# A change to a kernel

A Trainium2 kernel in Tile. Each change is traced through the code before it is run; then its result is given, and at the end why.

## The kernel

This version passes the check below.

~~~python
from contextlib import ExitStack
import concourse.bass as bass
import concourse.tile as tile
from concourse import mybir
from concourse.masks import make_identity
from concourse._compat import with_exitstack
F32 = mybir.dt.float32
AF = mybir.ActivationFunctionType
ALU = mybir.AluOpType
AX = mybir.AxisListType
PSUM = bass.MemoryType.PSUM
P = 128
EPS = 1e-5
@with_exitstack
def kernel_body(
    ctx: ExitStack,
    tc: tile.TileContext,
    x: bass.AP,
    ctx_in: bass.AP,
    g_xattn: bass.AP,
    g_ffn: bass.AP,
    ln_gamma: bass.AP,
    ln_beta: bass.AP,
    w_q: bass.AP,
    w_kv: bass.AP,
    w_out: bass.AP,
    b_out: bass.AP,
    gate: bass.AP,
    gate_w: bass.AP,
    gate_b: bass.AP,
    expert_w: bass.AP,
    expert_b: bass.AP,
    out: bass.AP,
):
    nc = tc.nc
    B, S, D = x.shape
    SK = ctx_in.shape[1]
    INNER = w_q.shape[1]
    DH = 64
    H = INNER // DH
    NPAIR = H // 2
    NC = D // P
    NE = expert_w.shape[0]
    NG = gate_w.shape[0]
    KM = 64
    SL = 16
    KR = SK - KM
    assert 0 < KR < SL and NPAIR * P == INNER and NPAIR == 8
    MAIN = H * KM
    REST = H * SL
    COLS = MAIN + REST
    NKC = COLS // P
    ONE = MAIN + KR
    ONE_PAIR = 0
    TPB = S // P
    NT = B * TPB
    SCALE = DH ** -0.5
    xf = x.flatten_outer_dims().rearrange("(t p) d -> t p d", p=P)
    of = out.flatten_outer_dims().rearrange("(t p) d -> t p d", p=P)
    const = ctx.enter_context(tc.tile_pool(name="const", bufs=1))
    ps_s = ctx.enter_context(tc.tile_pool(name="ps_s", bufs=1, space=PSUM))
    ps_t = ctx.enter_context(tc.tile_pool(name="ps_t", bufs=2, space=PSUM))
    ps_m = ctx.enter_context(tc.tile_pool(name="ps_m", bufs=3, space=PSUM))
    def tr_tile(name):
        return ps_t.tile([P, 4, P], F32, tag="tr", name=name)
    def mm_tile(name):
        return ps_m.tile([P, 512], F32, tag="mm", name=name)
    ident = const.tile([P, P], F32, name="ident")
    make_identity(nc, ident)
    eps_t = const.tile([P, 1], F32, name="eps_t")
    nc.gpsimd.memset(eps_t, EPS)
    revidx = const.tile([P, NG], F32, name="revidx")
    for e in range(NG):
        nc.gpsimd.memset(revidx[:, e : e + 1], float(NG - e))
    onehot = const.tile([P, 2 * SL], F32, name="onehot")
    nc.gpsimd.memset(onehot, 0.0)
    nc.gpsimd.memset(onehot[0:1, KR : KR + 1], 1.0)
    attn = const.tile([P, COLS], F32, name="attn")
    nc.gpsimd.memset(attn[:, MAIN:], 0.0)
    nc.gpsimd.memset(attn[:, ONE : ONE + 1], 1.0)
    blk = const.tile([P, NPAIR, P + 2 * SL], F32, name="blk")
    nc.gpsimd.memset(blk, 0.0)
    gam = const.tile([P, NC], F32, name="gam")
    bet = const.tile([P, NC], F32, name="bet")
    gates = const.tile([P, 3], F32, name="gates")
    gbias = const.tile([P, NG], F32, name="gbias")
    bout = const.tile([P, D], F32, name="bout")
    nc.gpsimd.memset(bout, 0.0)
    ebias = const.tile([NE, D], F32, name="ebias")
    gwT = const.tile([P, NC, NG], F32, name="gwT")
    nc.gpsimd.dma_start(gam, ln_gamma.rearrange("(c p) -> p c", p=P))
    nc.gpsimd.dma_start(bet, ln_beta.rearrange("(c p) -> p c", p=P))
    for n, g in enumerate((g_xattn, gate, g_ffn)):
        nc.gpsimd.dma_start(gates[:, n : n + 1], g.partition_broadcast(P))
    nc.gpsimd.dma_start(gbias, gate_b.partition_broadcast(P))
    nc.gpsimd.dma_start(bout[0:1, :], b_out.unsqueeze(0))
    nc.gpsimd.dma_start(ebias, expert_b)
    tg = const.tile([P, 3], F32, name="tg")
    nc.scalar.activation(tg, gates, AF.Tanh)
    gx = const.tile([P, 1], F32, name="gx")
    nc.vector.tensor_mul(gx, tg[:, 0:1], tg[:, 1:2])
    gf = tg[:, 2:3]
    kT = const.tile([P, NPAIR, B * SK], F32, name="kT")
    vT = const.tile([P, NPAIR, B * SK], F32, name="vT")
    wqT = const.tile([P, NPAIR, D], F32, name="wqT")
    wout = const.tile([P, NPAIR, D], F32, name="wout")
    we = [const.tile([P, NC, D], F32, name=f"we{e}") for e in range(NE)]
    m_sb = const.tile([P, NC, COLS], F32, name="m_sb")
    vw = const.tile([P, NKC, D], F32, name="vw")
    with tc.tile_pool(name="setup", bufs=1) as sp, tc.tile_pool(name="wstream", bufs=4) as wsp:
        cn = sp.tile([SK, B, D], F32, name="cn")
        nc.sync.dma_start(cn, ctx_in.rearrange("b k d -> k b d"))
        cT = sp.tile([P, NC, B * SK], F32, name="cT")
        for c in range(NC):
            ptr = tr_tile(f"ctr{c}")
            for b in range(B):
                nc.tensor.transpose(
                    ptr[:, b, :SK], cn[:, b, c * P : (c + 1) * P], ident[:SK, :SK]
                )
            nc.vector.tensor_copy(
                cT[:, c, :].rearrange("p (b k) -> p b k", b=B), ptr[:, :, :SK]
            )
        for s in range(INNER // P):
            w = wsp.tile([P, NC, 2 * P], F32, tag="ws", name=f"wkv{s}")
            nc.sync.dma_start(
                w, w_kv[:, s * 2 * P : (s + 1) * 2 * P].rearrange("(c p) n -> p c n", p=P)
            )
            for half in range(2):
                j = 2 * s + half
                pk = mm_tile(f"pkv{j}")
                for c in range(NC):
                    nc.tensor.matmul(
                        pk[:, : B * SK],
                        w[:, c, half * P : (half + 1) * P],
                        cT[:, c, :],
                        start=(c == 0),
                        stop=(c == NC - 1),
                    )
                dst = kT[:, j, :] if j < NPAIR else vT[:, j - NPAIR, :]
                if half:
                    nc.vector.tensor_copy(dst, pk[:, : B * SK])
                else:
                    nc.scalar.copy(dst, pk[:, : B * SK])
        for c in range(NC):
            w = wsp.tile([P, INNER], F32, tag="ws", name=f"wq{c}")
            nc.sync.dma_start(w, w_q[c * P : (c + 1) * P, :])
            for g in range(NPAIR // 4):
                ptr = tr_tile(f"qtr{c}_{g}")
                for jj in range(4):
                    j = 4 * g + jj
                    nc.tensor.transpose(ptr[:, jj, :], w[:, j * P : (j + 1) * P], ident)
                nc.vector.tensor_copy(
                    wqT[:, 4 * g : 4 * g + 4, c * P : (c + 1) * P], ptr
                )
        nc.sync.dma_start(wout, w_out.rearrange("(j p) n -> p j n", p=P))
        gwn = sp.tile([NG, D], F32, name="gwn")
        nc.gpsimd.dma_start(gwn, gate_w)
        ptr = tr_tile("gtr")
        for c in range(NC):
            nc.tensor.transpose(
                ptr[:, c, :NG], gwn[:, c * P : (c + 1) * P], ident[:NG, :NG]
            )
        nc.vector.tensor_copy(gwT, ptr[:, :, :NG])
    work = ctx.enter_context(tc.tile_pool(name="work", bufs=2))
    small = ctx.enter_context(tc.tile_pool(name="small", bufs=3))
    def fill_blk(b, src):
        k0 = b * SK
        for hh in range(2):
            r = slice(hh * DH, (hh + 1) * DH)
            nc.gpsimd.tensor_copy(
                blk[r, :, hh * KM : (hh + 1) * KM], src[r, :, k0 : k0 + KM]
            )
            nc.gpsimd.tensor_copy(
                blk[r, :, P + hh * SL : P + hh * SL + KR], src[r, :, k0 + KM : k0 + SK]
            )
    def build_m(b):
        fill_blk(b, kT)
        for c in range(NC):
            cs = slice(c * P, (c + 1) * P)
            for q in range(2):
                pm = mm_tile(f"pm{b}_{c}_{q}")
                for jj in range(4):
                    j = 4 * q + jj
                    nc.tensor.matmul(
                        pm[:, jj * P : (jj + 1) * P],
                        wqT[:, j, cs],
                        blk[:, j, :P],
                        start=True,
                        stop=True,
                    )
                nc.scalar.copy(m_sb[:, c, q * 512 : (q + 1) * 512], pm)
            pm = mm_tile(f"pm{b}_{c}_r")
            for j in range(NPAIR):
                nc.tensor.matmul(
                    pm[:, j * 2 * SL : (j + 1) * 2 * SL],
                    wqT[:, j, cs],
                    blk[:, j, P:],
                    start=True,
                    stop=True,
                )
            nc.scalar.copy(m_sb[:, c, MAIN:], pm[:, :REST])
    def build_vw(b):
        fill_blk(b, vT)
        for j in range(NPAIR):
            pv = mm_tile(f"pv{b}_{j}")
            nc.tensor.matmul(pv, blk[:, j, :P], wout[:, j, :], start=True, stop=True)
            nc.scalar.copy(vw[:, j, :], pv)
        for q in range(2):
            pv = mm_tile(f"pvr{b}_{q}")
            for jj in range(4):
                j = 4 * q + jj
                with_bias = j == ONE_PAIR
                rows = pv[jj * 2 * SL : (jj + 1) * 2 * SL, :]
                nc.tensor.matmul(
                    rows, blk[:, j, P:], wout[:, j, :], start=True, stop=not with_bias
                )
                if with_bias:
                    nc.tensor.matmul(rows, onehot, bout, start=False, stop=True)
            nc.scalar.copy(vw[:, NPAIR + q, :], pv)
    def layernorm(dst, src, name):
        st = small.tile([P, 6], F32, tag="st", name=f"st_{name}")
        nc.vector.bn_stats(st, src)
        mv = small.tile([P, 2], F32, tag="mv", name=f"mv_{name}")
        nc.vector.bn_aggr(mv, st)
        sd = small.tile([P, 1], F32, tag="sd", name=f"sd_{name}")
        nc.scalar.activation(sd, mv[:, 1:2], AF.Sqrt, bias=eps_t)
        rs = small.tile([P, 1], F32, tag="rs", name=f"rs_{name}")
        nc.vector.reciprocal(rs, sd)
        nc.vector.tensor_scalar(dst, src, mv[:, 0:1], rs, ALU.subtract, ALU.mult)
    xs, xnTs, x1s, hTs, cws = {}, {}, {}, {}, {}
    def load_x(i):
        xt = work.tile([P, D], F32, tag="x", name=f"x_{i}", bufs=3)
        nc.sync.dma_start(xt, xf[i])
        xs[i] = xt
    def prep(i):
        y = work.tile([P, D], F32, tag="y", name=f"y_{i}", bufs=1)
        layernorm(y, xs[i], f"a{i}")
        layernorm(y, y, f"b{i}")
        ptr = tr_tile(f"xtr{i}")
        for c in range(NC):
            nc.tensor.transpose(ptr[:, c, :], y[:, c * P : (c + 1) * P], ident)
        xnT = work.tile([P, NC, P], F32, tag="xnT", name=f"xnT_{i}", bufs=1)
        for c in range(NC):
            nc.scalar.activation(
                xnT[:, c, :],
                ptr[:, c, :],
                AF.Identity,
                bias=bet[:, c : c + 1],
                scale=gam[:, c : c + 1],
            )
        xnTs[i] = xnT
    def heads(t, n0, n1, width):
        return t[:, n0:n1].rearrange("p (h k) -> p h k", k=width)
    def scores_softmax(i):
        xnT = xnTs.pop(i)
        sc = ps_s.tile([P, COLS], F32, tag="sc", name=f"sc_{i}")
        for n0 in range(0, COLS, 512):
            n1 = min(n0 + 512, COLS)
            for c in range(NC):
                nc.tensor.matmul(
                    sc[:, n0:n1],
                    xnT[:, c, :],
                    m_sb[:, c, n0:n1],
                    start=(c == 0),
                    stop=(c == NC - 1),
                )
        s_main, a_main = heads(sc, 0, MAIN, KM), heads(attn, 0, MAIN, KM)
        s_rest = heads(sc, MAIN, COLS, SL)[:, :, :KR]
        a_rest = heads(attn, MAIN, COLS, SL)[:, :, :KR]
        mx = small.tile([P, H], F32, tag="mx", name=f"mx_{i}")
        mr = small.tile([P, H], F32, tag="mr", name=f"mr_{i}")
        nc.vector.tensor_reduce(mx, s_main, AX.X, ALU.max)
        nc.vector.tensor_reduce(mr, s_rest, AX.X, ALU.max)
        nc.vector.tensor_tensor(mx, mx, mr, ALU.max)
        for a, s, w in ((a_main, s_main, KM), (a_rest, s_rest, KR)):
            nc.vector.tensor_tensor(
                a, s, mx.unsqueeze(2).to_broadcast([P, H, w]), ALU.subtract
            )
            nc.scalar.activation(a, a, AF.Exp, scale=SCALE)
        sm = small.tile([P, H], F32, tag="sm", name=f"sm_{i}")
        sr = small.tile([P, H], F32, tag="sr", name=f"sr_{i}")
        nc.vector.tensor_reduce(sm, a_main, AX.X, ALU.add)
        nc.vector.tensor_reduce(sr, a_rest, AX.X, ALU.add)
        nc.vector.tensor_tensor(sm, sm, sr, ALU.add)
        ri = small.tile([P, H], F32, tag="ri", name=f"ri_{i}")
        nc.vector.reciprocal(ri, sm)
        for a, w in ((a_main, KM), (a_rest, KR)):
            nc.vector.tensor_tensor(
                a, a, ri.unsqueeze(2).to_broadcast([P, H, w]), ALU.mult
            )
    def attend(i):
        aTs = []
        for k0 in range(0, NKC, 4):
            n = min(4, NKC - k0)
            ptr = tr_tile(f"atr{i}_{k0}")
            for k in range(n):
                nc.tensor.transpose(
                    ptr[:, k, :], attn[:, (k0 + k) * P : (k0 + k + 1) * P], ident
                )
            aT = work.tile([P, 4, P], F32, tag="aT", name=f"aT_{i}_{k0}", bufs=3)
            nc.scalar.copy(aT[:, :n, :], ptr[:, :n, :])
            aTs.append(aT)
        po = mm_tile(f"po{i}")
        for k in range(NKC):
            nc.tensor.matmul(
                po, aTs[k // 4][:, k % 4, :], vw[:, k, :], start=(k == 0), stop=(k == NKC - 1)
            )
        x1 = work.tile([P, D], F32, tag="x1", name=f"x1_{i}", bufs=3)
        nc.vector.scalar_tensor_tensor(x1, po, gx, xs.pop(i), ALU.mult, ALU.add)
        x1s[i] = x1
    def norm_h(i):
        h = work.tile([P, D], F32, tag="h", name=f"h_{i}", bufs=1)
        layernorm(h, x1s[i], f"h{i}")
        ptr = tr_tile(f"htr{i}")
        for c in range(NC):
            nc.tensor.transpose(ptr[:, c, :], h[:, c * P : (c + 1) * P], ident)
        hT = work.tile([P, NC, P], F32, tag="hT", name=f"hT_{i}")
        nc.scalar.copy(hT, ptr)
        hTs[i] = hT
    def route(i):
        hT = hTs[i]
        pg = mm_tile(f"pg{i}")
        for c in range(NC):
            nc.tensor.matmul(
                pg[:, :NG], hT[:, c, :], gwT[:, c, :], start=(c == 0), stop=(c == NC - 1)
            )
        def t10(tag):
            return small.tile([P, NG], F32, tag=tag, name=f"{tag}_{i}")
        def t1(tag):
            return small.tile([P, 1], F32, tag=tag, name=f"{tag}_{i}")
        lg, p, c1, c2, s1, p2 = (t10(t) for t in ("lg", "p", "c1", "c2", "s1", "p2"))
        nm, se, rse, m1, b1, m2, b2, dn, dz, rd = (
            t1(t) for t in ("nm", "se", "rse", "m1", "b1", "m2", "b2", "dn", "dz", "rd")
        )
        nc.vector.tensor_tensor(lg, pg[:, :NG], gbias, ALU.add)
        nc.vector.tensor_reduce(nm, lg, AX.X, ALU.max, negate=True)
        nc.scalar.activation(p, lg, AF.Exp, bias=nm)
        nc.vector.tensor_reduce(se, p, AX.X, ALU.add)
        nc.vector.reciprocal(rse, se)
        nc.vector.tensor_scalar(p, p, rse, None, ALU.mult)
        nc.vector.tensor_reduce(m1, p, AX.X, ALU.max)
        nc.vector.scalar_tensor_tensor(c1, p, m1, revidx, ALU.is_equal, ALU.mult)
        nc.vector.tensor_reduce(b1, c1, AX.X, ALU.max)
        nc.vector.tensor_scalar(s1, c1, b1, None, ALU.is_equal)
        nc.vector.scalar_tensor_tensor(p2, s1, -2.0, p, ALU.mult, ALU.add)
        nc.vector.tensor_reduce(m2, p2, AX.X, ALU.max)
        nc.vector.scalar_tensor_tensor(c2, p2, m2, revidx, ALU.is_equal, ALU.mult)
        nc.vector.tensor_reduce(b2, c2, AX.X, ALU.max)
        nc.vector.scalar_tensor_tensor(s1, c2, b2, s1, ALU.is_equal, ALU.add)
        cw = small.tile([P, NE], F32, tag="cw", name=f"cw_{i}")
        nc.vector.tensor_tensor(cw, s1[:, :NE], p[:, :NE], ALU.mult)
        nc.vector.tensor_reduce(dn, cw, AX.X, ALU.add)
        nc.vector.tensor_scalar(dz, dn, 0.0, None, ALU.is_le)
        nc.vector.tensor_tensor(dn, dn, dz, ALU.add)
        nc.vector.reciprocal(rd, dn)
        nc.vector.tensor_scalar(cw, cw, rd, gf, ALU.mult, ALU.mult)
        cws[i] = cw
    def expert_bias(i):
        ptr = tr_tile(f"wtr{i}")
        nc.tensor.transpose(ptr[:NE, 0, :], cws[i], ident)
        cwT = small.tile([NE, P], F32, tag="cwT", name=f"cwT_{i}")
        nc.scalar.copy(cwT, ptr[:NE, 0, :])
        pb = mm_tile(f"pb{i}")
        nc.tensor.matmul(pb, cwT, ebias, start=True, stop=True)
        nc.vector.tensor_tensor(x1s[i], pb, x1s[i], ALU.add)
    def experts(i, es):
        for e in es:
            pe = mm_tile(f"pe{i}_{e}")
            for c in range(NC):
                nc.tensor.matmul(
                    pe, hTs[i][:, c, :], we[e][:, c, :], start=(c == 0), stop=(c == NC - 1)
                )
            nc.vector.scalar_tensor_tensor(
                x1s[i], pe, cws[i][:, e : e + 1], x1s[i], ALU.mult, ALU.add
            )
    load_x(0)
    load_x(1)
    for e in range(NE):
        nc.scalar.dma_start(we[e], expert_w[e].rearrange("(c p) n -> p c n", p=P))
    prep(0)
    build_m(0)
    build_vw(0)
    for i in range(NT + 1):
        last = i % TPB == TPB - 1 and i < NT - 1
        if i + 2 < NT:
            load_x(i + 2)
        if i < NT:
            scores_softmax(i)
            if last:
                build_m(i // TPB + 1)
        if i > 0:
            expert_bias(i - 1)
            experts(i - 1, range(NE // 2))
        if i < NT:
            attend(i)
            if last:
                build_vw(i // TPB + 1)
        if i + 1 < NT:
            prep(i + 1)
        if i < NT:
            norm_h(i)
        if i > 0:
            experts(i - 1, range(NE // 2, NE))
            nc.sync.dma_start(of[i - 1], x1s.pop(i - 1))
            hTs.pop(i - 1), cws.pop(i - 1)
        if i < NT:
            route(i)
_INS = [
    'x', 'ctx_1024', 'g_xattn', 'g_ffn', 'L0_xattn_ln_gamma', 'L0_xattn_ln_beta',
    'L0_xattn_w_q', 'L0_xattn_w_kv', 'L0_xattn_w_out', 'L0_xattn_b_out', 'L0_xattn_gate',
    'L0_ffn_gate_w', 'L0_ffn_gate_b', 'L0_ffn_expert_w', 'L0_ffn_expert_b',
]
_OUTS = [((4, 2048, 512), 'float32')]
def kernel(**inputs):
    import numpy as _np
    import concourse.bacc as _bacc
    import concourse.tile as _tile
    from concourse import mybir as _mybir
    from concourse.bass_utils import run_bass_kernel_spmd as _run
    nc = _bacc.Bacc("TRN2", target_bir_lowering=False, num_devices=1)
    arrays, args = {}, []
    for name in _INS:
        a = _np.ascontiguousarray(inputs[name])
        arrays[f"in_{name}_dram"] = a
        args.append(nc.dram_tensor(f"in_{name}_dram", a.shape, _mybir.dt.from_np(a.dtype), kind="ExternalInput").ap())
    for i, (shape, dtype) in enumerate(_OUTS):
        dt = _mybir.dt.from_np(_np.dtype(dtype))
        args.append(nc.dram_tensor(f"out_{i}_dram", shape, dt, kind="ExternalOutput").ap())
    with _tile.TileContext(nc) as tc:
        kernel_body(tc, *args)
    r = _run(nc, [arrays], core_ids=[0])
    got = tuple(r.results[0][f"out_{i}_dram"] for i in range(len(_OUTS)))
    return got[0]
~~~

## The check

Each version is built for the chip and then run in the instruction-level simulator with its race detector on. The run must end, and the outputs must be finite and agree with the reference within bounds. A version can fail by a data race, a semaphore race, a deadlock, NaN or inf, wrong values, a read of memory that it has not written, or a refusal by the build. The simulator fills memory that was never written with NaN and refuses most reads of bytes that still belong to an earlier tile. Tile gives a tile its slot at its first write; tiles of one tag take their slots in the order in which the code first writes them, while other ready work may be reordered; a deadlock over slots is found when the kernel is built.

## Change 1, to the kernel above

~~~diff
--- before.py
+++ after.py
@@ -5,10 +5,14 @@
 from concourse.masks import make_identity
 from concourse._compat import with_exitstack
 F32 = mybir.dt.float32
+BF16 = mybir.dt.bfloat16
+I32 = mybir.dt.int32
+U32 = mybir.dt.uint32
 AF = mybir.ActivationFunctionType
 ALU = mybir.AluOpType
 AX = mybir.AxisListType
 PSUM = bass.MemoryType.PSUM
+ENG = mybir.EngineType
 P = 128
 EPS = 1e-5
 @with_exitstack
@@ -42,25 +46,30 @@
     NC = D // P
     NE = expert_w.shape[0]
     NG = gate_w.shape[0]
-    KM = 64
-    SL = 16
-    KR = SK - KM
-    assert 0 < KR < SL and NPAIR * P == INNER and NPAIR == 8
-    MAIN = H * KM
-    REST = H * SL
-    COLS = MAIN + REST
-    NKC = COLS // P
-    ONE = MAIN + KR
-    ONE_PAIR = 0
+    assert NPAIR * P == INNER and NPAIR == 8
+    W2 = 2 * SK
+    COLS = H * SK
+    NKC = -(-(COLS + 1) // P)
+    KLAST = COLS + 1 - (NKC - 1) * P
+    PADC = NKC * P
     TPB = S // P
     NT = B * TPB
+    T = NT * P
     SCALE = DH ** -0.5
+    ROW = 520
+    CAP = T
+    NROWS = NE * CAP
+    BIG = 4 * NROWS
+    NS = NT + NE
+    GAP = W2 + P
     xf = x.flatten_outer_dims().rearrange("(t p) d -> t p d", p=P)
-    of = out.flatten_outer_dims().rearrange("(t p) d -> t p d", p=P)
+    of = out.flatten_outer_dims()
+    oft = of.rearrange("(t p) d -> t p d", p=P)
     const = ctx.enter_context(tc.tile_pool(name="const", bufs=1))
     ps_s = ctx.enter_context(tc.tile_pool(name="ps_s", bufs=1, space=PSUM))
     ps_t = ctx.enter_context(tc.tile_pool(name="ps_t", bufs=2, space=PSUM))
     ps_m = ctx.enter_context(tc.tile_pool(name="ps_m", bufs=3, space=PSUM))
+    hb = [tc.dram_tile([NROWS, ROW], F32, name=f"hb{k}") for k in range(2)]
     def tr_tile(name):
         return ps_t.tile([P, 4, P], F32, tag="tr", name=name)
     def mm_tile(name):
@@ -69,24 +78,42 @@
     make_identity(nc, ident)
     eps_t = const.tile([P, 1], F32, name="eps_t")
     nc.gpsimd.memset(eps_t, EPS)
-    revidx = const.tile([P, NG], F32, name="revidx")
-    for e in range(NG):
-        nc.gpsimd.memset(revidx[:, e : e + 1], float(NG - e))
-    onehot = const.tile([P, 2 * SL], F32, name="onehot")
+    ones_b = const.tile([P, P], BF16, name="ones_b")
+    nc.gpsimd.memset(ones_b, 1.0)
+    upper = const.tile([P, P], BF16, name="upper")
+    nc.gpsimd.memset(upper, 1.0)
+    nc.gpsimd.affine_select(
+        upper, upper, pattern=[[1, P]], compare_op=ALU.is_gt, fill=0.0,
+        base=0, channel_multiplier=-1,
+    )
+    iota_e = const.tile([P, NG], F32, name="iota_e")
+    nc.gpsimd.iota(iota_e, [[1, NG]], base=0, channel_multiplier=0, allow_small_or_imprecise_dtypes=True)
+    rowoff = const.tile([P, 2, NG], F32, name="rowoff")
+    nc.gpsimd.memset(rowoff, float(BIG))
+    for k in range(2):
+        for e in range(NE):
+            nc.gpsimd.memset(rowoff[:, k, e : e + 1], float(e * CAP))
+    tokid = const.tile([P, NT], I32, name="tokid")
+    nc.gpsimd.iota(tokid, [[P, NT]], base=0, channel_multiplier=1)
+    onehot = const.tile([P, P], F32, name="onehot")
     nc.gpsimd.memset(onehot, 0.0)
-    nc.gpsimd.memset(onehot[0:1, KR : KR + 1], 1.0)
-    attn = const.tile([P, COLS], F32, name="attn")
-    nc.gpsimd.memset(attn[:, MAIN:], 0.0)
-    nc.gpsimd.memset(attn[:, ONE : ONE + 1], 1.0)
-    blk = const.tile([P, NPAIR, P + 2 * SL], F32, name="blk")
-    nc.gpsimd.memset(blk, 0.0)
+    nc.gpsimd.memset(onehot[0:1, KLAST - 1 : KLAST], 1.0)
+    attns = []
+    for n in range(2):
+        a = const.tile([P, COLS + 1], F32, name=f"attn{n}")
+        nc.gpsimd.memset(a[:, COLS:], 1.0)
+        attns.append(a)
+    blks = []
+    for n in range(2):
+        b = const.tile([P, NPAIR * GAP + P], F32, name=f"blk{n}")
+        nc.gpsimd.memset(b, 0.0)
+        blks.append(b)
     gam = const.tile([P, NC], F32, name="gam")
     bet = const.tile([P, NC], F32, name="bet")
     gates = const.tile([P, 3], F32, name="gates")
     gbias = const.tile([P, NG], F32, name="gbias")
     bout = const.tile([P, D], F32, name="bout")
     nc.gpsimd.memset(bout, 0.0)
-    ebias = const.tile([NE, D], F32, name="ebias")
     gwT = const.tile([P, NC, NG], F32, name="gwT")
     nc.gpsimd.dma_start(gam, ln_gamma.rearrange("(c p) -> p c", p=P))
     nc.gpsimd.dma_start(bet, ln_beta.rearrange("(c p) -> p c", p=P))
@@ -94,17 +121,23 @@
         nc.gpsimd.dma_start(gates[:, n : n + 1], g.partition_broadcast(P))
     nc.gpsimd.dma_start(gbias, gate_b.partition_broadcast(P))
     nc.gpsimd.dma_start(bout[0:1, :], b_out.unsqueeze(0))
-    nc.gpsimd.dma_start(ebias, expert_b)
     tg = const.tile([P, 3], F32, name="tg")
     nc.scalar.activation(tg, gates, AF.Tanh)
     gx = const.tile([P, 1], F32, name="gx")
     nc.vector.tensor_mul(gx, tg[:, 0:1], tg[:, 1:2])
     gf = tg[:, 2:3]
-    kT = const.tile([P, NPAIR, B * SK], F32, name="kT")
-    vT = const.tile([P, NPAIR, B * SK], F32, name="vT")
-    wqT = const.tile([P, NPAIR, D], F32, name="wqT")
-    wout = const.tile([P, NPAIR, D], F32, name="wout")
-    we = [const.tile([P, NC, D], F32, name=f"we{e}") for e in range(NE)]
+    big = const.tile([P, NE * NC * D], F32, name="big")
+    we = big.rearrange("p (e c d) -> p e c d", e=NE, c=NC)
+    o = 0
+    wqT = big[:, o : o + NPAIR * D].rearrange("p (j d) -> p j d", j=NPAIR)
+    o += NPAIR * D
+    wout = big[:, o : o + NPAIR * D].rearrange("p (j d) -> p j d", j=NPAIR)
+    o += NPAIR * D
+    kT = big[:, o : o + NPAIR * B * SK].rearrange("p (j k) -> p j k", j=NPAIR)
+    o += NPAIR * B * SK
+    vT = big[:, o : o + NPAIR * B * SK].rearrange("p (j k) -> p j k", j=NPAIR)
+    o += NPAIR * B * SK
+    assert o <= NE * NC * D
     m_sb = const.tile([P, NC, COLS], F32, name="m_sb")
     vw = const.tile([P, NKC, D], F32, name="vw")
     with tc.tile_pool(name="setup", bufs=1) as sp, tc.tile_pool(name="wstream", bufs=4) as wsp:
@@ -163,60 +196,47 @@
         nc.vector.tensor_copy(gwT, ptr[:, :, :NG])
     work = ctx.enter_context(tc.tile_pool(name="work", bufs=2))
     small = ctx.enter_context(tc.tile_pool(name="small", bufs=3))
-    def fill_blk(b, src):
-        k0 = b * SK
+    def fill_blk(blk, b, src):
+        v = blk[:, : NPAIR * GAP].rearrange("p (j g) -> p j g", j=NPAIR)
         for hh in range(2):
             r = slice(hh * DH, (hh + 1) * DH)
             nc.gpsimd.tensor_copy(
-                blk[r, :, hh * KM : (hh + 1) * KM], src[r, :, k0 : k0 + KM]
-            )
-            nc.gpsimd.tensor_copy(
-                blk[r, :, P + hh * SL : P + hh * SL + KR], src[r, :, k0 + KM : k0 + SK]
+                v[r, :, P + hh * SK : P + (hh + 1) * SK], src[r, :, b * SK : (b + 1) * SK]
             )
     def build_m(b):
-        fill_blk(b, kT)
-        for c in range(NC):
-            cs = slice(c * P, (c + 1) * P)
-            for q in range(2):
-                pm = mm_tile(f"pm{b}_{c}_{q}")
-                for jj in range(4):
-                    j = 4 * q + jj
+        blk = blks[0]
+        fill_blk(blk, b, kT)
+        for j0, j1 in ((0, 3), (3, 6), (6, 8)):
+            for c in range(NC):
+                pm = mm_tile(f"pm{b}_{c}_{j0}")
+                for j in range(j0, j1):
                     nc.tensor.matmul(
-                        pm[:, jj * P : (jj + 1) * P],
-                        wqT[:, j, cs],
-                        blk[:, j, :P],
+                        pm[:, (j - j0) * W2 : (j - j0 + 1) * W2],
+                        wqT[:, j, c * P : (c + 1) * P],
+                        blk[:, j * GAP + P : (j + 1) * GAP],
                         start=True,
                         stop=True,
                     )
-                nc.scalar.copy(m_sb[:, c, q * 512 : (q + 1) * 512], pm)
-            pm = mm_tile(f"pm{b}_{c}_r")
-            for j in range(NPAIR):
+                nc.scalar.copy(m_sb[:, c, j0 * W2 : j1 * W2], pm[:, : (j1 - j0) * W2])
+    def build_vw(b):
+        blk = blks[1]
+        fill_blk(blk, b, vT)
+        for k in range(NKC):
+            js = [j for j in range(NPAIR) if j * W2 < (k + 1) * P and (j + 1) * W2 > k * P]
+            last = k == NKC - 1
+            pv = mm_tile(f"pv{b}_{k}")
+            for n, j in enumerate(js):
+                a = j * GAP + P + k * P - j * W2
                 nc.tensor.matmul(
-                    pm[:, j * 2 * SL : (j + 1) * 2 * SL],
-                    wqT[:, j, cs],
-                    blk[:, j, P:],
-                    start=True,
-                    stop=True,
+                    pv,
+                    blk[:, a : a + P],
+                    wout[:, j, :],
+                    start=(n == 0),
+                    stop=(n == len(js) - 1 and not last),
                 )
-            nc.scalar.copy(m_sb[:, c, MAIN:], pm[:, :REST])
-    def build_vw(b):
-        fill_blk(b, vT)
-        for j in range(NPAIR):
-            pv = mm_tile(f"pv{b}_{j}")
-            nc.tensor.matmul(pv, blk[:, j, :P], wout[:, j, :], start=True, stop=True)
-            nc.scalar.copy(vw[:, j, :], pv)
-        for q in range(2):
-            pv = mm_tile(f"pvr{b}_{q}")
-            for jj in range(4):
-                j = 4 * q + jj
-                with_bias = j == ONE_PAIR
-                rows = pv[jj * 2 * SL : (jj + 1) * 2 * SL, :]
-                nc.tensor.matmul(
-                    rows, blk[:, j, P:], wout[:, j, :], start=True, stop=not with_bias
-                )
-                if with_bias:
-                    nc.tensor.matmul(rows, onehot, bout, start=False, stop=True)
-            nc.scalar.copy(vw[:, NPAIR + q, :], pv)
+            if last:
+                nc.tensor.matmul(pv, onehot, bout, start=False, stop=True)
+            nc.scalar.copy(vw[:, k, :], pv)
     def layernorm(dst, src, name):
         st = small.tile([P, 6], F32, tag="st", name=f"st_{name}")
         nc.vector.bn_stats(st, src)
@@ -227,19 +247,19 @@
         rs = small.tile([P, 1], F32, tag="rs", name=f"rs_{name}")
         nc.vector.reciprocal(rs, sd)
         nc.vector.tensor_scalar(dst, src, mv[:, 0:1], rs, ALU.subtract, ALU.mult)
-    xs, xnTs, x1s, hTs, cws = {}, {}, {}, {}, {}
+    xs, xnTs, x1s, hrs, masks = {}, {}, {}, {}, {}
     def load_x(i):
-        xt = work.tile([P, D], F32, tag="x", name=f"x_{i}", bufs=3)
+        xt = work.tile([P, D], F32, tag="x", name=f"x_{i}", bufs=4)
         nc.sync.dma_start(xt, xf[i])
         xs[i] = xt
     def prep(i):
-        y = work.tile([P, D], F32, tag="y", name=f"y_{i}", bufs=1)
+        y = work.tile([P, D], F32, tag="y", name=f"y_{i}", bufs=2)
         layernorm(y, xs[i], f"a{i}")
         layernorm(y, y, f"b{i}")
         ptr = tr_tile(f"xtr{i}")
         for c in range(NC):
             nc.tensor.transpose(ptr[:, c, :], y[:, c * P : (c + 1) * P], ident)
-        xnT = work.tile([P, NC, P], F32, tag="xnT", name=f"xnT_{i}", bufs=1)
+        xnT = work.tile([P, NC, P], F32, tag="xnT", name=f"xnT_{i}", bufs=2)
         for c in range(NC):
             nc.scalar.activation(
                 xnT[:, c, :],
@@ -249,8 +269,8 @@
                 scale=gam[:, c : c + 1],
             )
         xnTs[i] = xnT
-    def heads(t, n0, n1, width):
-        return t[:, n0:n1].rearrange("p (h k) -> p h k", k=width)
+    def heads(t):
+        return t[:, :COLS].rearrange("p (h k) -> p h k", k=SK)
     def scores_softmax(i):
         xnT = xnTs.pop(i)
         sc = ps_s.tile([P, COLS], F32, tag="sc", name=f"sc_{i}")
@@ -264,147 +284,315 @@
                     start=(c == 0),
                     stop=(c == NC - 1),
                 )
-        s_main, a_main = heads(sc, 0, MAIN, KM), heads(attn, 0, MAIN, KM)
-        s_rest = heads(sc, MAIN, COLS, SL)[:, :, :KR]
-        a_rest = heads(attn, MAIN, COLS, SL)[:, :, :KR]
+        attn = attns[i % 2]
+        s, a = heads(sc), heads(attn)
         mx = small.tile([P, H], F32, tag="mx", name=f"mx_{i}")
-        mr = small.tile([P, H], F32, tag="mr", name=f"mr_{i}")
-        nc.vector.tensor_reduce(mx, s_main, AX.X, ALU.max)
-        nc.vector.tensor_reduce(mr, s_rest, AX.X, ALU.max)
-        nc.vector.tensor_tensor(mx, mx, mr, ALU.max)
-        for a, s, w in ((a_main, s_main, KM), (a_rest, s_rest, KR)):
-            nc.vector.tensor_tensor(
-                a, s, mx.unsqueeze(2).to_broadcast([P, H, w]), ALU.subtract
-            )
-            nc.scalar.activation(a, a, AF.Exp, scale=SCALE)
+        nc.vector.tensor_reduce(mx, s, AX.X, ALU.max)
+        nc.vector.tensor_tensor(
+            a, s, mx.unsqueeze(2).to_broadcast([P, H, SK]), ALU.subtract
+        )
+        nc.scalar.activation(attn[:, :COLS], attn[:, :COLS], AF.Exp, scale=SCALE)
         sm = small.tile([P, H], F32, tag="sm", name=f"sm_{i}")
-        sr = small.tile([P, H], F32, tag="sr", name=f"sr_{i}")
-        nc.vector.tensor_reduce(sm, a_main, AX.X, ALU.add)
-        nc.vector.tensor_reduce(sr, a_rest, AX.X, ALU.add)
-        nc.vector.tensor_tensor(sm, sm, sr, ALU.add)
+        nc.vector.tensor_reduce(sm, a, AX.X, ALU.add)
         ri = small.tile([P, H], F32, tag="ri", name=f"ri_{i}")
         nc.vector.reciprocal(ri, sm)
-        for a, w in ((a_main, KM), (a_rest, KR)):
-            nc.vector.tensor_tensor(
-                a, a, ri.unsqueeze(2).to_broadcast([P, H, w]), ALU.mult
-            )
+        nc.vector.tensor_tensor(
+            a, a, ri.unsqueeze(2).to_broadcast([P, H, SK]), ALU.mult
+        )
     def attend(i):
+        attn = attns[i % 2]
         aTs = []
         for k0 in range(0, NKC, 4):
             n = min(4, NKC - k0)
             ptr = tr_tile(f"atr{i}_{k0}")
-            for k in range(n):
-                nc.tensor.transpose(
-                    ptr[:, k, :], attn[:, (k0 + k) * P : (k0 + k + 1) * P], ident
-                )
             aT = work.tile([P, 4, P], F32, tag="aT", name=f"aT_{i}_{k0}", bufs=3)
-            nc.scalar.copy(aT[:, :n, :], ptr[:, :n, :])
+            for k in range(k0, k0 + n):
+                m = KLAST if k == NKC - 1 else P
+                nc.tensor.transpose(ptr[:m, k - k0, :], attn[:, k * P : k * P + m], ident)
+            full = n if k0 + n < NKC else n - 1
+            nc.scalar.copy(aT[:, :full, :], ptr[:, :full, :])
+            if full < n:
+                nc.scalar.copy(aT[:KLAST, full, :], ptr[:KLAST, full, :])
             aTs.append(aT)
         po = mm_tile(f"po{i}")
         for k in range(NKC):
+            m = KLAST if k == NKC - 1 else P
             nc.tensor.matmul(
-                po, aTs[k // 4][:, k % 4, :], vw[:, k, :], start=(k == 0), stop=(k == NKC - 1)
+                po, aTs[k // 4][:m, k % 4, :], vw[:m, k, :], start=(k == 0), stop=(k == NKC - 1)
             )
         x1 = work.tile([P, D], F32, tag="x1", name=f"x1_{i}", bufs=3)
         nc.vector.scalar_tensor_tensor(x1, po, gx, xs.pop(i), ALU.mult, ALU.add)
-        x1s[i] = x1
-    def norm_h(i):
-        h = work.tile([P, D], F32, tag="h", name=f"h_{i}", bufs=1)
-        layernorm(h, x1s[i], f"h{i}")
+        st = nc.scalar.dma_start(oft[i], x1)
+        hr = work.tile([P, ROW], F32, tag="hr", name=f"hr_{i}", bufs=4)
+        layernorm(hr[:, :D], x1, f"h{i}")
+        hrs[i] = hr
+    def gate_logits(i):
+        hr = hrs[i]
         ptr = tr_tile(f"htr{i}")
         for c in range(NC):
-            nc.tensor.transpose(ptr[:, c, :], h[:, c * P : (c + 1) * P], ident)
-        hT = work.tile([P, NC, P], F32, tag="hT", name=f"hT_{i}")
+            nc.tensor.transpose(ptr[:, c, :], hr[:, c * P : (c + 1) * P], ident)
+        hT = work.tile([P, NC, P], F32, tag="hT", name=f"hT_{i}", bufs=3)
         nc.scalar.copy(hT, ptr)
-        hTs[i] = hT
-    def route(i):
-        hT = hTs[i]
         pg = mm_tile(f"pg{i}")
         for c in range(NC):
             nc.tensor.matmul(
                 pg[:, :NG], hT[:, c, :], gwT[:, c, :], start=(c == 0), stop=(c == NC - 1)
             )
-        def t10(tag):
-            return small.tile([P, NG], F32, tag=tag, name=f"{tag}_{i}")
-        def t1(tag):
-            return small.tile([P, 1], F32, tag=tag, name=f"{tag}_{i}")
-        lg, p, c1, c2, s1, p2 = (t10(t) for t in ("lg", "p", "c1", "c2", "s1", "p2"))
-        nm, se, rse, m1, b1, m2, b2, dn, dz, rd = (
-            t1(t) for t in ("nm", "se", "rse", "m1", "b1", "m2", "b2", "dn", "dz", "rd")
-        )
+        return pg
+    csum = [small.tile([P, 2, NG], BF16, tag="cs", name="cs_init")]
+    nc.vector.memset(csum[0], 0.0)
+    scatters = []
+    def choose(i, pg):
+        def t1(tag, n=1, dt=F32):
+            return small.tile([P, n], dt, tag=tag, name=f"{tag}_{i}")
+        lg, p, v8, w2, wk = t1("lg", NG), t1("p", NG), t1("v8", 8), t1("w2", 2), t1("wk", 2)
+        i8 = t1("i8", 8, U32)
+        nm, se, rse, dn, rd = (t1(t) for t in ("nm", "se", "rse", "dn", "rd"))
         nc.vector.tensor_tensor(lg, pg[:, :NG], gbias, ALU.add)
         nc.vector.tensor_reduce(nm, lg, AX.X, ALU.max, negate=True)
         nc.scalar.activation(p, lg, AF.Exp, bias=nm)
         nc.vector.tensor_reduce(se, p, AX.X, ALU.add)
         nc.vector.reciprocal(rse, se)
         nc.vector.tensor_scalar(p, p, rse, None, ALU.mult)
-        nc.vector.tensor_reduce(m1, p, AX.X, ALU.max)
-        nc.vector.scalar_tensor_tensor(c1, p, m1, revidx, ALU.is_equal, ALU.mult)
-        nc.vector.tensor_reduce(b1, c1, AX.X, ALU.max)
-        nc.vector.tensor_scalar(s1, c1, b1, None, ALU.is_equal)
-        nc.vector.scalar_tensor_tensor(p2, s1, -2.0, p, ALU.mult, ALU.add)
-        nc.vector.tensor_reduce(m2, p2, AX.X, ALU.max)
-        nc.vector.scalar_tensor_tensor(c2, p2, m2, revidx, ALU.is_equal, ALU.mult)
-        nc.vector.tensor_reduce(b2, c2, AX.X, ALU.max)
-        nc.vector.scalar_tensor_tensor(s1, c2, b2, s1, ALU.is_equal, ALU.add)
-        cw = small.tile([P, NE], F32, tag="cw", name=f"cw_{i}")
-        nc.vector.tensor_tensor(cw, s1[:, :NE], p[:, :NE], ALU.mult)
-        nc.vector.tensor_reduce(dn, cw, AX.X, ALU.add)
-        nc.vector.tensor_scalar(dz, dn, 0.0, None, ALU.is_le)
-        nc.vector.tensor_tensor(dn, dn, dz, ALU.add)
+        nc.vector.max(v8, p)
+        nc.vector.max_index(i8, v8, p)
+        idx = t1("idx", 2)
+        nc.vector.tensor_copy(idx, i8[:, 0:2])
+        msk = small.tile([P, 2, NG], BF16, tag="msk", name=f"msk_{i}")
+        nc.vector.tensor_tensor(
+            msk,
+            iota_e.unsqueeze(1).to_broadcast([P, 2, NG]),
+            idx.unsqueeze(2).to_broadcast([P, 2, NG]),
+            ALU.is_equal,
+        )
+        masks[i] = msk
+        nc.vector.scalar_tensor_tensor(
+            w2, idx, float(NE), v8[:, 0:2], ALU.is_lt, ALU.mult
+        )
+        nc.vector.tensor_reduce(dn, w2, AX.X, ALU.add)
+        nc.vector.scalar_tensor_tensor(dn, dn, 0.0, dn, ALU.is_le, ALU.add)
         nc.vector.reciprocal(rd, dn)
-        nc.vector.tensor_scalar(cw, cw, rd, gf, ALU.mult, ALU.mult)
-        cws[i] = cw
-    def expert_bias(i):
-        ptr = tr_tile(f"wtr{i}")
-        nc.tensor.transpose(ptr[:NE, 0, :], cws[i], ident)
-        cwT = small.tile([NE, P], F32, tag="cwT", name=f"cwT_{i}")
-        nc.scalar.copy(cwT, ptr[:NE, 0, :])
-        pb = mm_tile(f"pb{i}")
-        nc.tensor.matmul(pb, cwT, ebias, start=True, stop=True)
-        nc.vector.tensor_tensor(x1s[i], pb, x1s[i], ALU.add)
-    def experts(i, es):
-        for e in es:
-            pe = mm_tile(f"pe{i}_{e}")
-            for c in range(NC):
-                nc.tensor.matmul(
-                    pe, hTs[i][:, c, :], we[e][:, c, :], start=(c == 0), stop=(c == NC - 1)
-                )
-            nc.vector.scalar_tensor_tensor(
-                x1s[i], pe, cws[i][:, e : e + 1], x1s[i], ALU.mult, ALU.add
-            )
-    load_x(0)
-    load_x(1)
-    for e in range(NE):
-        nc.scalar.dma_start(we[e], expert_w[e].rearrange("(c p) n -> p c n", p=P))
+        hr = hrs[i]
+        nc.vector.tensor_scalar(hr[:, D : D + 2], w2, rd, gf, ALU.mult, ALU.mult)
+        nc.gpsimd.tensor_copy(hr[:, D + 2 : D + 3].bitcast(I32), tokid[:, i : i + 1])
+    def dispatch(i):
+        msk, hr = masks.pop(i), hrs.pop(i)
+        c0 = csum[0]
+        pp = mm_tile(f"pp{i}")
+        m2 = msk.rearrange("p k e -> p (k e)")
+        nc.tensor.matmul(pp[:, : 2 * NG], upper, m2, start=True, stop=False)
+        nc.tensor.matmul(
+            pp[:, : 2 * NG], ones_b, c0.rearrange("p k e -> p (k e)"), start=False, stop=True
+        )
+        c1 = small.tile([P, 2, NG], BF16, tag="cs", name=f"cs_{i}")
+        nc.vector.tensor_tensor(c1, c0, msk, ALU.add)
+        csum[0] = c1
+        pos = small.tile([P, 2, NG], F32, tag="pos", name=f"pos_{i}")
+        nc.vector.tensor_tensor(
+            pos, pp[:, : 2 * NG].rearrange("p (k e) -> p k e", k=2), rowoff, ALU.add
+        )
+        nc.vector.tensor_tensor(pos, pos, msk, ALU.mult)
+        dst = small.tile([P, 2], I32, tag="dst", name=f"dst_{i}")
+        with nc.allow_low_precision("row numbers are whole and below 2^24"):
+            nc.vector.tensor_reduce(dst, pos, AX.X, ALU.add)
+        for k in range(2):
+            ins = nc.gpsimd.indirect_dma_start(
+                out=hb[k],
+                out_offset=bass.IndirectOffsetOnAxis(ap=dst[:, k : k + 1], axis=0),
+                in_=hr[:, :],
+                in_offset=None,
+                bounds_check=NROWS - 1,
+                oob_is_err=False,
+            )
+            tc.declare_no_dep(ins.ins, group="scatter", reason="rows of one bucket differ")
+            tc.add_to_no_dep_group("scatter", ins.ins)
+    for i in range(3):
+        load_x(i)
     prep(0)
     build_m(0)
     build_vw(0)
+    scores_softmax(0)
+    prep(1)
     for i in range(NT + 1):
-        last = i % TPB == TPB - 1 and i < NT - 1
+        if i + 3 < NT:
+            load_x(i + 3)
+        if i + 1 < NT:
+            if (i + 1) % TPB == 0:
+                build_m((i + 1) // TPB)
+            scores_softmax(i + 1)
+        pg = gate_logits(i - 1) if i > 0 else None
         if i + 2 < NT:
-            load_x(i + 2)
-        if i < NT:
-            scores_softmax(i)
-            if last:
-                build_m(i // TPB + 1)
+            prep(i + 2)
         if i > 0:
-            expert_bias(i - 1)
-            experts(i - 1, range(NE // 2))
+            choose(i - 1, pg)
         if i < NT:
             attend(i)
-            if last:
-                build_vw(i // TPB + 1)
-        if i + 1 < NT:
-            prep(i + 1)
-        if i < NT:
-            norm_h(i)
+            if (i + 1) % TPB == 0 and i + 1 < NT:
+                build_vw((i + 1) // TPB)
         if i > 0:
-            experts(i - 1, range(NE // 2, NE))
-            nc.sync.dma_start(of[i - 1], x1s.pop(i - 1))
-            hTs.pop(i - 1), cws.pop(i - 1)
-        if i < NT:
-            route(i)
+            dispatch(i - 1)
+        if i == NT - TPB + 1:
+            for e in range(NE):
+                nc.sync.dma_start(we[:, e], expert_w[e].rearrange("(c p) n -> p c n", p=P))
+    pc = mm_tile("pc")
+    nc.tensor.matmul(
+        pc[:, : 2 * NG], ones_b, csum[0].rearrange("p k e -> p (k e)"), start=True, stop=True
+    )
+    ph = ctx.enter_context(tc.tile_pool(name="ph2", bufs=1))
+    eb = m_sb.rearrange("p c n -> p (c n)")[:, : NE * D].rearrange("p (e d) -> p e d", e=NE)
+    nc.sync.dma_start(eb, expert_b.partition_broadcast(P))
+    cnt = ph.tile([P, 2, NE], F32, name="cnt")
+    nc.vector.tensor_copy(
+        cnt, pc[:, : 2 * NG].rearrange("p (k e) -> p k e", k=2)[:, :, :NE]
+    )
+    it = ph.tile([P, NS], F32, name="it")
+    nc.gpsimd.iota(it, [[1, NS]], base=0, channel_multiplier=0, allow_small_or_imprecise_dtypes=True)
+    i128 = ph.tile([P, NT], F32, name="i128")
+    nc.gpsimd.iota(i128, [[P, NT]], base=0, channel_multiplier=0, allow_small_or_imprecise_dtypes=True)
+    iota_p = ph.tile([P, 1], F32, name="iota_p")
+    nc.gpsimd.iota(iota_p, [[0, 1]], base=0, channel_multiplier=1, allow_small_or_imprecise_dtypes=True)
+    cmp = ph.tile([P, NE, NT], F32, name="cmp")
+    nt = ph.tile([P, 2, NE], F32, name="nt")
+    send = ph.tile([P, 2, NE], F32, name="send")
+    for k in range(2):
+        nc.vector.tensor_tensor(
+            cmp,
+            cnt[:, k, :].unsqueeze(2).to_broadcast([P, NE, NT]),
+            i128.unsqueeze(1).to_broadcast([P, NE, NT]),
+            ALU.is_gt,
+        )
+        nc.vector.tensor_reduce(nt[:, k, :], cmp, AX.X, ALU.add)
+    nc.vector.tensor_copy(send, nt)
+    for e in range(1, NE):
+        nc.vector.tensor_tensor(
+            send[:, :, e : e + 1], send[:, :, e : e + 1], send[:, :, e - 1 : e], ALU.add
+        )
+    end = ph.tile([P, 2, NE + 1], F32, name="end")
+    nc.vector.memset(end[:, :, NE:], 0.0)
+    nc.vector.tensor_tensor(end[:, :, :NE], send, nt, ALU.subtract)
+    nc.vector.scalar_tensor_tensor(
+        end[:, :, :NE], end[:, :, :NE], float(P), cnt, ALU.mult, ALU.add
+    )
+    dend = ph.tile([P, 2, NE], F32, name="dend")
+    nc.vector.tensor_tensor(dend, end[:, :, 1:], end[:, :, :NE], ALU.subtract)
+    drow = ph.tile([P, 2, NE], F32, name="drow")
+    nc.vector.tensor_scalar(drow, nt, -float(P), float(CAP), ALU.mult, ALU.add)
+    r0 = ph.tile([P, 2, NS], I32, name="r0")
+    ei = ph.tile([P, 2, NS], I32, name="ei")
+    ok = ph.tile([P, 2, NS], I32, name="ok")
+    ge = ph.tile([P, NS, NE], F32, name="ge")
+    gm = ph.tile([P, NS, NE], F32, name="gm")
+    f1 = ph.tile([P, NS], F32, name="f1")
+    f2 = ph.tile([P, NS], F32, name="f2")
+    f3 = ph.tile([P, NS], F32, name="f3")
+    def per_tile(v):
+        return v.unsqueeze(1).to_broadcast([P, NS, NE])
+    for k in range(2):
+        nc.vector.tensor_tensor(
+            ge, it.unsqueeze(2).to_broadcast([P, NS, NE]), per_tile(send[:, k, :]), ALU.is_ge
+        )
+        nc.vector.tensor_reduce(f1, ge, AX.X, ALU.add)
+        nc.vector.tensor_scalar(ei[:, k, :], f1, float(NE - 1), None, ALU.min)
+        nc.vector.tensor_tensor(gm, ge, per_tile(drow[:, k, :]), ALU.mult)
+        nc.vector.tensor_reduce(f2, gm, AX.X, ALU.add)
+        nc.vector.scalar_tensor_tensor(f2, it, float(P), f2, ALU.mult, ALU.add)
+        nc.vector.tensor_scalar(
+            r0[:, k, :], f2, float(NROWS - P), None, ALU.min
+        )
+        nc.vector.tensor_tensor(gm, ge, per_tile(dend[:, k, :]), ALU.mult)
+        nc.vector.tensor_reduce(f3, gm, AX.X, ALU.add)
+        nc.vector.scalar_tensor_tensor(f3, it, -float(P), f3, ALU.mult, ALU.add)
+        nc.vector.tensor_scalar(f3, f3, end[:, k, 0:1], None, ALU.add)
+        nc.vector.tensor_scalar(ok[:, k, :], f3, iota_p, None, ALU.is_gt)
+    slots = [(k, s) for k in range(2) for s in range(NS)]
+    hss, toks, accs, hsTs, prev = {}, {}, {}, {}, {"ga": [], "sa": []}
+    def slot_load(n):
+        k, s = slots[n]
+        r = nc.values_load(
+            r0[0:1, k, s : s + 1],
+            engines=[ENG.SP],
+            min_val=0,
+            max_val=NROWS - P,
+            skip_runtime_bounds_check_because="the table clamps it",
+        )
+        hs = work.tile([P, ROW], F32, tag="hr", name=f"hs_{n}", bufs=4)
+        nc.sync.dma_start(hs, hb[k][bass.ds(r, P), :])
+        hss[n] = hs
+    def slot_acc(n):
+        k, s = slots[n]
+        hs = hss[n]
+        tok = small.tile([P, 1], I32, tag="tok", name=f"tok_{n}", bufs=6)
+        nc.vector.memset(tok, BIG)
+        nc.vector.copy_predicated(tok, ok[:, k, s : s + 1], hs[:, D + 2 : D + 3].bitcast(I32))
+        toks[n] = tok
+        acc = work.tile([P, D], F32, tag="x", name=f"acc_{n}", bufs=4)
+        ins = nc.gpsimd.indirect_dma_start(
+            out=acc,
+            out_offset=None,
+            in_=of,
+            in_offset=bass.IndirectOffsetOnAxis(ap=tok[:, 0:1], axis=0),
+            bounds_check=T - 1,
+            oob_is_err=False,
+        )
+        tc.declare_no_dep(ins.ins, group=f"sc{k}", reason="tokens of one pass differ")
+        tc.add_to_no_dep_group(f"ga{k}", ins.ins)
+        accs[n] = acc
+    def slot_tr(n):
+        hs = hss[n]
+        ptr = tr_tile(f"str{n}")
+        for c in range(NC):
+            nc.tensor.transpose(ptr[:, c, :], hs[:, c * P : (c + 1) * P], ident)
+        hsT = work.tile([P, NC, P], F32, tag="hT", name=f"hsT_{n}", bufs=3)
+        nc.scalar.copy(hsT, ptr)
+        hsTs[n] = hsT
+    def slot_mm(n):
+        k, s = slots[n]
+        e = nc.values_load(
+            ei[0:1, k, s : s + 1],
+            engines=[ENG.PE, ENG.DVE],
+            min_val=0,
+            max_val=NE - 1,
+            skip_runtime_bounds_check_because="the table clamps it",
+        )
+        hsT = hsTs.pop(n)
+        pe = mm_tile(f"pe{n}")
+        for c in range(NC):
+            nc.tensor.matmul(
+                pe,
+                hsT[:, c, :],
+                we[:, bass.ds(e, 1), c, :].rearrange("p e d -> p (e d)"),
+                start=(c == 0),
+                stop=(c == NC - 1),
+            )
+        hs, acc, tok = hss.pop(n), accs.pop(n), toks.pop(n)
+        t = work.tile([P, D], F32, tag="y", name=f"yb_{n}", bufs=2)
+        nc.vector.tensor_tensor(
+            t, pe, eb[:, bass.ds(e, 1), :].rearrange("p e d -> p (e d)"), ALU.add
+        )
+        nc.vector.scalar_tensor_tensor(
+            acc, t, hs[:, D + k : D + k + 1], acc, ALU.mult, ALU.add
+        )
+        ins = nc.gpsimd.indirect_dma_start(
+            out=of,
+            out_offset=bass.IndirectOffsetOnAxis(ap=tok[:, 0:1], axis=0),
+            in_=acc,
+            in_offset=None,
+            bounds_check=T - 1,
+            oob_is_err=False,
+        )
+        tc.declare_no_dep(ins.ins, group=f"sc{k}", reason="tokens of one pass differ")
+        tc.declare_no_dep(ins.ins, group=f"ga{k}", reason="tokens of one pass differ")
+        tc.add_to_no_dep_group(f"sc{k}", ins.ins)
+    N = len(slots)
+    for n in range(-3, N):
+        if 0 <= n + 3 < N:
+            slot_load(n + 3)
+        if 0 <= n + 2 < N:
+            slot_acc(n + 2)
+        if 0 <= n + 1 < N:
+            slot_tr(n + 1)
+        if n >= 0:
+            slot_mm(n)
 _INS = [
     'x', 'ctx_1024', 'g_xattn', 'g_ffn', 'L0_xattn_ln_gamma', 'L0_xattn_ln_beta',
     'L0_xattn_w_q', 'L0_xattn_w_kv', 'L0_xattn_w_out', 'L0_xattn_b_out', 'L0_xattn_gate',
~~~

### Trace

1. The hunks in order.
   - Constants: `BF16`, `I32`, `U32`, `ENG`.
   - Shapes: the 64+rest key layout becomes `COLS = H * SK`, with `NKC`, `KLAST`, `GAP`, `ROW = 520`, `CAP = T` and `BIG`.
   - DRAM: two buckets `hb[0..1]`.
   - Const pool: `upper`, `ones_b`, `iota_e`, `rowoff`, `tokid`, a wider `onehot`, two `attn`, two `blk`; `wqT`, `wout`, `kT`, `vT` and later `we` share one tile, `big`.
   - `fill_blk`, `build_m` and `build_vw` are rewritten over a gapped block.
   - Pool depths: `x` 4, `y` 2, `xnT` 2, `hT` 3, new tag `hr` 4.
   - Softmax is one part. `attend` stores x1 to the output and normalises into `hr`.
   - `gate_logits`, `choose` and `dispatch` replace dense routing with a row scatter.
   - After the loop: count tables, then slots that load bucket rows, gather output rows, multiply by a runtime-chosen expert and scatter back.

2. Dimensions. x is (4, 2048, 512), so `B=4`, `D=512`, `NC=4`, `NT=64`, `T=8192`, with `H=16`. `SK` is not printed; the old assert puts it between 65 and 79. Take 77 as a sample: `W2=154`, `COLS=1232`, `NKC=10`, `KLAST=81`, `GAP=282`. `NE` is not printed either; `assert o <= NE * NC * D` needs 13120 <= 2048·NE, which holds for 8.

3. PSUM. `sc` is 1232 fp32 = 4928 bytes, 3 banks. `ps_t` takes 2 and `ps_m` 3, together 8. `build_m` groups of 3·154 = 462 columns fit a bank. This closes.

4. SBUF for the sample sizes. The const pool is about 139 KB, of which `big` is 65536, `m_sb` 19712, `vw` 20480, `blks` 19072, `attns` about 9920. `work` is 43136, `small` about 3.2 KB, `ph2` about 10 KB. The total is near 196 KB against the about 208 KiB that the Trainium skill's SBUF page gives as usable. No overflow is seen.

5. `build_vw`: does a window leave the zero padding? For k=0, j=0 the window starts at column 128 and spans 128. For k=1, j=0 the offset is 128, so columns 256..383: 26 real columns, then gap, ending before the next block at 410. For k=1, j=1 the offset is 128-154 = -26, starting in the gap. For k=9 only j=7 qualifies: offset 74, end 7·282+128+74+128 = 2304, under 2384. `onehot` puts the bias at row 80, which matches attention column 1232, set to 1.0. Closed for the sample.

6. `attend` tail. For k0=8, n=2, `full=1`; the partial block is copied by `aT[:KLAST, full, :]` and read with `[:m]`. For `SK` up to 71, `NKC` would be 9, n=1 and `full=0`, giving an empty copy. That depends on the unprinted size and stays open.

7. Slots of the first loop. `load_x(i + 3)` needs x_{i-1}, released by `attend(i-1)` in the previous trip. `hr_i` is written in `attend(i)` and last read in `dispatch(i)` one trip later, so two of four are live. `attns[(i+1)%2]` was last read by `attend(i-1)`. `pg` is held from `gate_logits` to `choose`, with no other `mm` tile written between them. No slot cycle appears. `wk` is never written or read.

8. `big` reuse. The `we` DMAs are issued at i = 49; the last `build_m` and `build_vw` run at i = 47. Both are views of one tile, so overlaps are tracked. `eb` lies over `m_sb` after `scores_softmax(63)`. Closed.

9. Who writes `hr` before `dispatch` reads it? The tile is `[P, ROW]` = 520 columns. The writers are `layernorm(hr[:, :D], x1, ...)` for columns 0..511, `hr[:, D : D + 2]` for 512..513, and `hr[:, D + 2 : D + 3]` for 514. Nothing writes 515..519. The scatter has `in_=hr[:, :]`, all 520. Is there a memset of the tile, or a later writer? None in `attend`, `choose` or `dispatch`. So `dispatch(0)` reads 5 columns, 20 bytes on each of 128 partitions, that this tile never wrote.

10. What do those bytes hold? For hr_0 they are fresh memory, or bytes released by the `setup` and `wstream` pools, which closed before `work` opened. For hr_4 the slot was hr_0's, and the five columns were not rewritten. Either way the read is of never-written bytes or of bytes still an earlier tile's. The columns carry no meaning afterwards, but the DMA reads them all the same.

11. Routing arithmetic. `upper[p,i]` is 1 for i > p, so `pp` counts earlier tokens in the tile and `ones_b` adds earlier tiles. Per-partition counts reach at most 64, exact in bf16. Unselected dummy gates get `BIG`, past `NROWS - 1`, and are dropped. Positions stay below 2^24. Closed.

12. Slot tables. For slot it of expert e the row is it·128 + sum over earlier experts of (CAP - 128·nt) = e·CAP + 128·(it - start). `f3` telescopes to end_e - 128·it, compared with `iota_p`. Both close.

13. Further unwritten reads. `slot_load` copies all 128 rows from `hb[k][bass.ds(r, P), :]`, while an expert's last tile generally holds fewer valid rows, and spare slots hold none. Those DRAM rows have no writer. In `slot_acc`, tokens left at `BIG` are out of bounds with `oob_is_err=False`, so their `acc` rows are not filled, yet `scalar_tensor_tensor(acc, t, ..., acc, ...)` reads all 128 partitions. `acc` uses tag `x`, so those rows hold an earlier tile's data. The final scatter drops them, so valid output rows would stay clean, but the reads take place. These come after the loop, later than step 9.

14. Phase-two depth. `hs` n..n+3 are 4 live of 4, with hs_{n-1} released by `slot_mm(n-1)`. `acc` keeps 3 of 4, `hsT` 2 of 3. The no-dep groups separate passes by k, so pass 1 gathers still follow the pass 0 scatters traced before them. No cycle or clear race is seen.

15. Weighing. The arithmetic, slot order and space hold for the sample sizes. The first fault met on every schedule is `dispatch(0)`'s scatter of `hr[:, :]`, with columns 515..519 never written. The unwritten `hb` rows are a later fault of the same kind, with NaN on the way as the neighbouring outcome. The empty copy is conditional on `SK`. The forecast is a read of unwritten or earlier-tile bytes.

Verdict before the run: it reads memory that it has not written, or goes out of bounds (chance of passing: 13 in 100).

### Result

The version read memory that it had not written, or went out of bounds.

~~~text
RuntimeError: Attempt to read data for sbuf tensor hr_0_628 (id: 89) accessed memory that's potentially conflicting with
  - wq1_296 (line 178, id: 40)
~~~

## Trying a fix

Step 9 found it: `hr_0` has columns 515 to 519 unwritten, and `dispatch(0)` scatters `hr[:, :]`; the earlier owner in the message is `wq1`. Those columns need a writer. Step 13's partly gathered `acc` is also given a fill before its gather.

~~~diff
--- before.py
+++ after.py
@@ -326,4 +326,5 @@
         hr = work.tile([P, ROW], F32, tag="hr", name=f"hr_{i}", bufs=4)
         layernorm(hr[:, :D], x1, f"h{i}")
+        nc.gpsimd.memset(hr[:, D + 3 :], 0.0)
         hrs[i] = hr
     def gate_logits(i):
@@ -527,4 +528,5 @@
         toks[n] = tok
         acc = work.tile([P, D], F32, tag="x", name=f"acc_{n}", bufs=4)
+        nc.vector.memset(acc, 0.0)
         ins = nc.gpsimd.indirect_dma_start(
             out=acc,
~~~

The writers of `hr` now cover 512 + 2 + 1 + 5 = 520 columns, and every row of `acc` is written before the gather, which waits for the fill. No tile or slot is added. The main risk left is `hb`: partly filled and spare slots still load rows that no scatter wrote. NaN there should stay in rows that the final scatter drops, unless the read itself is refused. The unordered gather and scatter groups are a smaller risk. Chance of passing: 62 in 100.

The patched version produced NaN or inf.

~~~text
NonfiniteError: hb0_69 has 4680 nan elements, 7.03125%
~~~

### A second try, on top of the first

The first fault is gone: the scatters of `hr` ran, and the `hb` read that the first forecast left open now shows. The message counts 4680 NaN elements, 7.03125% of the read, so the read has 66560 = 128 · 520 elements and 4680 is 9 rows of `ROW = 520`. That is one load by `slot_load` from `hb[0]`, whose block holds 119 scattered rows. The line of the change is `nc.sync.dma_start(hs, hb[k][bass.ds(r, P), :])`: it always takes 128 rows, while `dispatch` writes only as many as tokens chose the expert. Spare slots, clamped to `NROWS - P`, read the last rows likewise. Masking after the load comes too late. Every row of both buckets needs a finite value before the scatters, whatever the counts turn out to be, so both are zero-filled bucket by bucket.

~~~diff
--- before.py
+++ after.py
@@ -79,4 +79,6 @@
     eps_t = const.tile([P, 1], F32, name="eps_t")
     nc.gpsimd.memset(eps_t, EPS)
+    zrow = const.tile([P, ROW], F32, name="zrow")
+    nc.gpsimd.memset(zrow, 0.0)
     ones_b = const.tile([P, P], BF16, name="ones_b")
     nc.gpsimd.memset(ones_b, 1.0)
@@ -410,4 +412,10 @@
     for i in range(3):
         load_x(i)
+    for k in range(2):
+        for e in range(NE):
+            nc.sync.dma_start(
+                hb[k][e * CAP : (e + 1) * CAP, :].rearrange("(p n) r -> p n r", p=P),
+                zrow.unsqueeze(1).to_broadcast([P, CAP // P, ROW]),
+            )
     prep(0)
     build_m(0)
~~~

The fills cover all `NROWS` rows of both buckets, and the fills are outside group "scatter", so the first scatter into each bucket waits for them. Tail and spare rows then load as zeros, and their tokens stay at `BIG`. `zrow` adds 2080 bytes per partition. Each fill has 64 runs per partition, far below the descriptor limit. Risks are the broadcast source of the DMA, the large transfers, and a race in the unordered groups not reached before. Chance of passing: 70 in 100.

The patched version passed the check.

The run confirms the patch under the check, though it was not run on a chip. It cures both unwritten reads: the `hr` tail and all `NROWS` bucket rows now have writers. It gives up some overlap: the first scatter into each bucket waits for the fills, though a bucket has `NE * CAP` rows and the scatters write at most `T` of them, one in `NE`. Not every row needed a value, as the second try said: the loads reach only the 128-row blocks that hold scattered rows, and the last 128 rows. Filling the unscattered rows of those blocks would be enough. The `acc` fill was never tested alone.

## Why change 1 failed

The deciding rule is the check's: it refuses most reads of bytes that still belong to an earlier tile, and the read of `hr_0` was one of them. `work` opens after `setup` and `wstream` close, so a new tile there can lie where theirs lay, and owns only the bytes it has written. The first message names the tensors but not the instruction; the scatter must be the reader, since `gate_logits(0)`, the only other reader of `hr_0`, takes columns below `D`, all written by `layernorm`.

The second fault falls under the rule on unwritten memory: the simulator fills it with NaN, and a scatter whose row count depends on the data does not write a whole bucket.

Before the change `layernorm` filled all of `h`, the padding of `attn` had its memset, and there were no DRAM buckets.

By the code, a chip would not be harmed by the first fault: columns 515..519 go to `hb` and back into `hs`, where only `:D`, `D + k` and `D + 2` are used. The unwritten rows of `hb` are masked as well, since `ok` leaves their `tok` at `BIG` and the last scatter drops them; no run shows whether a NaN left in such a row could reach other rows through the transpose in `slot_tr`.

The trace in hindsight. Step 9 decided the first fault, and its count is right. Step 10 also foresaw the `wstream` owner. Step 13 foresaw the second: a block of `hb` with fewer scattered rows than the load takes, which the second run showed once the `hr` tail was written.

A false step. Step 11: "Unselected dummy gates get `BIG`". `pos` is multiplied by `msk`, so unselected gates give 0; selected gates with index `NE` or above give `BIG` plus their count.

Step 13's other point, the partly gathered `acc`, was filled in the first try. The patched version passed with `attend`'s tail copy unchanged, so step 6's doubt did not bear on these inputs. Steps 2 to 6 rest on an unprinted `SK`.

To carry over. When a change pads a row tile and then moves the whole row by DMA, add up the columns each writer covers and compare with the width of the DMA's source; padding that the DMA reads needs a writer even if nobody uses it, or the DMA must leave it out. Do the same for the rows of a buffer filled by a data-dependent scatter and read back in whole blocks.
